# A change to a kernel

A Trainium2 kernel in raw Bass. Each change is traced through the code before it is run; then its result is given, and at the end why.

## The inputs

The reference program's inputs, by name, type and shape:

~~~text
x: float32 [8, 256, 256]
ctx_2048: float32 [8, 64, 256]
mask_Bx1xSxS2_ff0: float32 [8, 1, 256, 64]
mask_BxS2_ik0: int32 [8, 64]
L0_xattn_Wq: float32 [256, 256]
L0_xattn_bq: float32 [256]
L0_xattn_Wk: float32 [256, 64]
L0_xattn_bk: float32 [64]
L0_xattn_Wv: float32 [256, 64]
L0_xattn_bv: float32 [64]
L0_xattn_Wo: float32 [256, 256]
L0_xattn_bo: float32 [256]
L0_xattn_gamma: float32 [256]
L0_xattn_beta: float32 [256]
L1_xattn_q_w: float32 [256, 256]
L1_xattn_q_b: float32 [256]
L1_xattn_kv_w: float32 [256, 512]
L1_xattn_kv_b: float32 [512]
L1_xattn_out_w: float32 [256, 256]
L1_xattn_out_b: float32 [256]
L1_xattn_postnorm_w: float32 [256]
L1_xattn_mlp_w1: float32 [256, 1024]
L1_xattn_mlp_b1: float32 [1024]
L1_xattn_mlp_w2: float32 [1024, 256]
L1_xattn_mlp_b2: float32 [256]
L2_xattn_w_q: float32 [256, 256]
L2_xattn_w_k: float32 [256, 256]
L2_xattn_w_v: float32 [256, 256]
L2_xattn_w_o: float32 [256, 256]
L2_xattn_alpha: float32 []
L3_xattn_ln1_scale: float32 [256]
L3_xattn_ln1_offset: float32 [256]
L3_xattn_wq1: float32 [256, 2048]
L3_xattn_bq1: float32 [2048]
L3_xattn_wk1: float32 [256, 2048]
L3_xattn_bk1: float32 [2048]
L3_xattn_wv1: float32 [256, 2048]
L3_xattn_bv1: float32 [2048]
L3_xattn_wo1: float32 [2048, 256]
L3_xattn_bo1: float32 [256]
L3_xattn_bias_k1: float32 [1, 1, 16, 128]
L3_xattn_bias_v1: float32 [1, 1, 16, 128]
L3_xattn_ln2_scale: float32 [256]
L3_xattn_ln2_offset: float32 [256]
L3_xattn_wq2: float32 [256, 2048]
L3_xattn_bq2: float32 [2048]
L3_xattn_wk2: float32 [256, 2048]
L3_xattn_bk2: float32 [2048]
L3_xattn_wv2: float32 [256, 2048]
L3_xattn_bv2: float32 [2048]
L3_xattn_wo2: float32 [2048, 256]
L3_xattn_bo2: float32 [256]
L3_xattn_bias_k2: float32 [1, 1, 16, 128]
L3_xattn_bias_v2: float32 [1, 1, 16, 128]
L3_xattn_ln_mlp_scale: float32 [256]
L3_xattn_ln_mlp_offset: float32 [256]
L3_xattn_w_fc1: float32 [256, 1024]
L3_xattn_b_fc1: float32 [1024]
L3_xattn_w_fc2: float32 [1024, 256]
L3_xattn_b_fc2: float32 [256]
~~~

## The kernel

This version passes the check below. Parts that the changes do not touch are left out, as marked.

~~~python
from contextlib import ExitStack
import numpy as np
import concourse.bass as bass
from concourse import mybir
F32 = mybir.dt.float32
I32 = mybir.dt.int32
F32R = mybir.dt.float32r
BF16 = mybir.dt.bfloat16
ALU = mybir.AluOpType
ACT = mybir.ActivationFunctionType
X = mybir.AxisListType.X
PARTS = ((0, 0), (0, 1), (1, 0))
# ... lines 13 to 18 left out
P = 128
D = 256
KT = D // P
B = 8
S = 256
SC = 64
QT_B = S // P
NQ = B * QT_B
T = B * S
C = B * SC
HALF = P // 2
H0, G0, D0 = 32, 8, 8
SCALE0 = float(1.0 / np.sqrt(np.float32(D0)))
EPS0 = 1e-6
H1, D1 = 16, 16
QUADS, PIECES, UNITS = H1 // 4, 5, 2 * H1
# ... lines 35 to 42 left out
QC = CH // P
# ... lines 44 to 58 left out
W0 = dict(wq=(0, 512), wk=(512, 512), wo=(1024, 512), wv=(1536, 128))
# ... lines 60 to 65 left out
        self.sem, self.steps, self.per, self.k = sem(name), list(steps), len(steps), 0
        assert len(set(self.steps)) == self.per, name
    def now(self, i, step):
        return (i + 1) * self.per + (self.steps.index(step) + 1)
# ... lines 70 to 79 left out
        self.sem, self.per, self.seed = sem(name), per, per + 1
        owned.append(self)
    def at(self, i, k=0):
# ... lines 83 to 87 left out
        self.sem, self.per, self.seed = earlier.sem, per, earlier.end(iterations)
# ... lines 89 to 93 left out
def build(nc, io, out):
    ctx = ExitStack()
    with ctx:
# ... lines 97 to 100 left out
        ps = ctx.enter_context(nc.psum_tensor("ps", [P, 8, 512], F32))
# ... lines 102 to 107 left out
        ident = cst[:, 0:P]
        def const(name, k=0):
            return cst[:, CONST[name][0] + k:CONST[name][0] + k + 1]
        def pvec(name, kt):
            c = VECS.index(name) * KT + kt
            return vec[:, c:c + 1]
# ... lines 114 to 116 left out
        def prow(name):
            k = ROWS.index(name)
            return row1[:, k, :] if k < len(ROWS) - 3 else row3[:, k - (len(ROWS) - 3), :]
        def wt(tile, cols, name):
            a, n = cols[name]
            return tile[:, a:a + n].rearrange("p (k n) -> p k n", k=KT)
        upto2 = ExitStack()
        row1 = sb("row1", [P, len(ROWS) - 3, D], where=upto2)
        early = ExitStack()
        xT = sb("xT", [P, KT, T], where=early)
# ... lines 127 to 132 left out
        w0 = sb("w0", [P, 1664], where=l0)
# ... lines 134 to 138 left out
        qp0 = [sb(f"qp0_{n}", [P, KT, S], F32R, where=l0) for n in ("high", "low")]
        kp0 = [sb(f"kp0_{n}", [P, KT, 4 * SC], F32R, where=l0) for n in ("high", "low")]
        p0 = [sb(f"p0_{u}", [P, 1024], where=l0) for u in range(4)]
        mx0 = [sb(f"mx0_{u}", [P, H0 // 2], where=l0) for u in range(4)]
        pT0 = [sb(f"pT0_{t}", [P, 8, P], where=l0) for t in range(2)]
        oT0 = [sb(f"oT0_{t}", [P, 2 * P], where=l0) for t in range(2)]
        ri0 = sb("ri0", [P, H0], where=l0)
        ao0 = sb("ao0", [P, D], where=l0)
        aoT0 = sb("aoT0", [P, KT, P], where=l0)
        xb0 = [sb(f"xb0_{t}", [P, D], where=l0) for t in range(2)]
        y0 = sb("y0", [P, D], where=l0)
        st0 = sb("st0", [P, 6], where=l0)
        mv0 = [sb(f"mv0_{t}", [P, 4], where=l0) for t in range(2)]
        xn0 = [sb(f"xn0_{t}", [P, D], where=l0) for t in range(2)]
        xg0 = sb("xg0", [P, D], where=l0)
# ... lines 154 to 169 left out
        t1 = {n: sb(f"{n}1", [P, KT, S], where=l1) for n in "qk"}
        pt1 = {n: [sb(f"{n}p1_{t}", [P, 3, KT, S], BF16, where=l1) for t in range(2)] for n in "qk"}
        oz1 = sb("oz1", [3 * H1, KEYS1], BF16, where=l1)
        l1p = ExitStack()
        tc1 = sb("tc1", [P, KT, C], where=l1p)
        pc1 = sb("pc1", [P, 3, KT, C], BF16, where=l1p)
# ... lines 176 to 183 left out
            part = lambda name, shape: [sb(f"{name}{m}_{c}", shape, F32R, where=where) for c in ("high", "low")]
# ... lines 185 to 224 left out
        cp3 = [sb(f"cp3_{n}", [P, KT, C], F32R, where=prep) for n in ("high", "low")]
        wh3 = [sb(f"wh3_{t}", [P, SPLIT], F32R, where=prep) for t in range(2)]
        wl3 = [sb(f"wl3_{t}", [P, SPLIT], F32R, where=prep) for t in range(2)]
        kh = [sb(f"kh_{n}", [P, C], F32R, where=prep) for n in ("high", "low")]
        vh = [sb(f"vh_{n}", [P, C], F32R, where=prep) for n in ("high", "low")]
# ... lines 230 to 258 left out
        pdv = Steps(sem, "prep_dve", ["ones", "k0", "v0", "m1", "v1"])
# ... lines 260 to 265 left out
        E0 = tallies("l0_pe", own_pe, q=1, scores=4, turned_a=4, turned_b=4, values=4, heads=4, heads_turned=2, projected=2, normed_turned=2)
        A0 = tallies("l0_act", own_act, q_high=1, heads_out=4, weights=4, high=4, heads_turned=2, normed_turned=2)
        D0t = tallies("l0_dve", own_dve, q_low=1, masked=4, maxima=4, inverse=2, heads=2, sums=2, stats=2,
                      mean=2, eps=2, normed=2)
        G0s = tallies("l0_pool", own_pool, k_high=1, k_low=1, shifted=4, root=2, scaled=2, rows=2, bias=2)
        E1 = tallies("l1_pe", own_pe, k_ctx=1, q=1, k=1, v=1, scores=UNITS, max_turned=1, pieces=QUADS * PIECES, heads=QUADS,
                     heads_back=2, heads_turned=1, projected=1, normed_turned=1)
        A1 = tallies("l1_act", own_act, q=1, k=1, q_high=1, k_high=1, v=1, max_high=1, weights=QUADS * PIECES, heads=QUADS,
                     heads_turned=1, normed_turned=1, k_ctx=1, k_ctx_high=1)
        D1t = tallies("l1_dve", own_dve, maxima=UNITS, max_low=1, inverse=2, heads=2, sums=1, squares=2,
                      mean=1, normed=1)
        G1 = tallies("l1_pool", own_pool, k_ctx_rest=1, k_ctx_mid=1, k_ctx_low=1, rows=2, values_zero=2, values_ones=2, q_rest=1, k_rest=1, q_mid=1, k_mid=1, q_low=1, k_low=1, values=1,
# ... lines 278 to 288 left out
        DM = [mlp_counts(D1t, B, h_low=("maxima", FT), wa_low=("inverse", 4), wb_high=("squares", 4), x_high=("sums", 1),
                         stats=("heads", QC), mean=("mean", QC), eps=("normed", QC), normed=("max_low", QC))]
        DM[0].update(mlp_counts(G1, B, first=("k_ctx_rest", QC), rows=("k_ctx_mid", QC)))
        GM = [mlp_counts(G1, B, x_low=("q_low", 1), wb_low=("k_low", 4), root=("root", QC), xb=("bias", QC))]
        for of, steps in ((EM, dict(up=FT, down=QC, turned=QC)), (AM, dict(gelu=FT, h_high=FT, xc=QC, wa_high=4)),
                          (DM, dict(h_low=FT, wa_low=4, wb_high=4, x_high=1, stats=QC, mean=QC, eps=QC, normed=QC, first=QC, rows=QC)),
                          (GM, dict(x_low=1, wb_low=4, root=QC, xb=QC))):
# ... lines 296 to 298 left out
        E2 = mlp_counts(E1, B, keys=("q", 1), keys_q=("k", 1), values=("v", 1), values_out=("max_turned", 2), turned=("pieces", 1),
                        scores=("heads_turned", 1), weights_turned=("projected", 1), out=("normed_turned", 1))
# ... lines 301 to 312 left out
        E3 = tallies("attn_pe", own_pe, normed=2, scores=2, turned_a=2, turned_b=2, turned_bias=2, out=2)
# ... lines 314 to 320 left out
        def feed(a, i, k):
            s = 2 * i + k - FEED
            if not a or s < 0:
                return []
            out = [("N", s), ("A", s)] if s < QC else []
            out += [("T", s - 1), ("a", s - 1)] if 1 <= s <= QC else []
            out += [("X", 0)] if s == QC else []
            out += [("x", 0)] if s == QC + 1 else []
            out += [("C", s - QC), ("c", s - QC)] if QC <= s < QC + 4 else []
            return out
        def settle(eng):
            eng.nop(nofuse=True)
        q_parts = nc.dram_tensor("q_parts", (B, 3 * KT, P, S), BF16, kind="Internal").ap()
        bias_rows = nc.dram_tensor("bias_rows", (2, H3, BIAS_ROWS, C), BF16, kind="Internal").ap()
        k_parts = nc.dram_tensor("k_parts", (B, 3 * KT, P, KEYS1), BF16, kind="Internal").ap()
# ... lines 336 to 347 stand in the diff
                "T P U P U t V P U P U W P U h J w j P U P U P U P U P U U V M h m r").split()
        assert [SLOT.count(x) for x in "UPVh"] == [UNITS, QUADS * PIECES, QUADS, QUADS]
        OF_BATCH = dict(U=1, P=0, Q=3, K=3, W=1, T=-1, J=-1, N=-2, M=1, q=3, k=3, w=1, t=-1, j=-1, n=-2, m=1, r=-1,
                        B0=-1, B1=-1, b0=-1, b1=-1)
        EARLY = 2
        SLOTS = range(EARLY - 3, B + 2)
        def slot(n):
            out = []
            for at, step in enumerate(SLOT):
                k = SLOT[:at].count(step)
                if step in "Vh":
                    quad = QUADS * n + k - 1
# ... lines 360 to 389 left out
            def wait(t, i, k=0):
                sp.wait_ge(t.sem, t.at(i, k))
                settle(sp)
# ... lines 393 to 478 left out
        def _(pe):
            mm, tr = nc.tensor.matmul, nc.tensor.transpose
# ... lines 481 to 497 left out
            last.then_inc(ppe.sem, ppe.did("v0"))
            pe.wait_ge(dma_k, 32)
            pe.wait_ge(dma_xT0, 16)
            def wait(t, i, k=0):
                pe.wait_ge(t.sem, t.at(i, k))
            def keys_ctx1():
                pe.wait_ge(dma_w1, 16)
                for mt in range(KT):
                    for kt in range(KT):
                        last = mm(ps[:, 4 + mt, :], wt(w1, W1, "wk")[:, kt, mt * P:(mt + 1) * P], cT[:, kt, :],
                                  start=kt == 0, stop=kt == KT - 1)
                last.then_inc(E1["k_ctx"].sem, 1)
            def queries0(i):
                for mt in range(KT):
                    for kt in range(KT):
                        last = mm(ps[:, 7, mt * S:(mt + 1) * S], wt(w0, W0, "wq")[:, kt, mt * P:(mt + 1) * P],
                                  xT[:, kt, bass.ds(i * S, S)], start=kt == 0, stop=kt == KT - 1)
                last.then_inc(E0["q"].sem, 1)
            def scores0(i, u):
# ... lines 517 to 526 left out
                last.then_inc(E0["scores"].sem, 1)
            def turn0(i, u):
                wait(A0["weights"], i, u)
                wait(A0["high"], i, u - 1)
                for half, name in ((0, "a"), (1, "b")):
                    if half:
                        wait(A0["heads_out"], i, u - 1)
                    for n in range(4):
                        blk = 4 * half + n
                        last = tr(ps[:, 4 + half, n * P:(n + 1) * P], p0[u][:, blk * P:(blk + 1) * P], ident)
                    last.then_inc(E0[f"turned_{name}"].sem, 1)
            def values0(i, u):
                wait(A0["high"], i, u)
                for c in range(2):
                    for j in range(4):
                        blk = 8 * (u % 2) + 4 * c + j
                        g = 4 * ((blk // 2) % 2) + blk // 4
                        last = mm(ps[32 * j:32 * j + 32, 5, c * P:(c + 1) * P],
                                  vbd[:, i * G0 + g, :, :].rearrange("p h d -> p (h d)"), pT0[u % 2][:, 4 * c + j, :], start=True, stop=True)
                last.then_inc(E0["values"].sem, 1)
            def heads0(i, k):
                wait(A0["heads_out"], i, k)
                if k % 2 == 0:
                    wait(D0t["heads"], i, k // 2 - 1)
# ... lines 551 to 588 stand in the diff
                        x = xT[:, kt, i * S:(i + 1) * S]
                        lhs, rhs = ((x[:, half * P:(half + 1) * P], wt(w1, W1, "wv")[:, kt, :]) if name == "v" else
                                    (wt(w1, W1, "w" + name)[:, kt, half * P:(half + 1) * P], x))
                        last = mm(ps[:, bank, half * S:(half + 1) * S], lhs, rhs, start=kt == 0, stop=kt == KT - 1)
                last.then_inc(E1[name].sem, 1)
            def early1(i):
                wait(D0t["masked"], B - 1, 2 + i)
                project1(i, "q", 2 * i)
                project1(i, "k", 2 * i + 1)
            def values_ctx1():
                wait(A1["q"], EARLY - 1)
                wait(A1["k"], EARLY - 1)
                for b in range(B):
                    for hf in range(2):
                        for kt in range(KT):
                            last = mm(ps[HALF * hf:HALF * (hf + 1), b // 2, (b % 2) * D:(b % 2 + 1) * D],
# ... lines 605 to 631 stand in the diff
                    pe.wait_ge(dma_rows, 9 * 16)
                    wait(G1["mask"], i)
                wait(D1t["maxima"], i, u - 2)
                if i == 0 and u < 2:
                    pe.wait_ge(pdv.sem, pdv.now(0, "v1"))
                h, t = u // 2, u % 2
                mm(ps[:, u % 2, 0:KEYS1], qs1[i % 3][0:MASK_ROW + 1, h, t * P:(t + 1) * P], ks1[i % 3][0:MASK_ROW + 1, h, :],
                   start=True, stop=True).then_inc(E1["scores"].sem, 1)
            def piece1(i, p):
                g, r = p // PIECES, p % PIECES
                if p == 0:
                    pe.wait_ge(dma_max, 64 * (i + 1))
                    if i == 0:
                        pe.wait_ge(pdv.sem, pdv.now(0, "v1"))
                wait(A1["weights"], i, p - 3)
# ... lines 647 to 669 left out
                last.then_inc(E1["heads"].sem, 1)
# ... lines 671 to 686 left out
                last.then_inc(E1["projected"].sem, 1)
# ... lines 688 to 752 left out
                last.then_inc(EM[1]["turned"].sem, 1)
# ... lines 754 to 801 left out
                    last.then_inc(E2["turned"].sem, 1)
# ... lines 803 to 808 left out
                    last.then_inc(E2["scores"].sem, 1)
# ... lines 810 to 818 left out
            def mlp_down(m, w, i, first):
# ... lines 820 to 822 left out
                for f in range(FT):
# ... lines 824 to 831 left out
                    for t in tiles:
                        high, low = (h[:, f, t * P:(t + 1) * P] for h in w["h"])
# ... lines 834 to 842 left out
                            pe.wait_ge(D3t["rows"].sem, attn_end(D3t["rows"], 1))
# ... lines 844 to 848 left out
            pe.wait_ge(A1["normed_turned"].sem, A1["normed_turned"].end(B))
            pe.wait_ge(D1t["normed"].sem, D1t["normed"].end(B))
# ... lines 851 to 876 left out
                last.then_inc(EH["scores"].sem, 1)
# ... lines 878 to 901 left out
                last.then_inc(EH["bias"].sem, 1)
# ... lines 903 to 920 left out
            def attend(a):
                def wait(t, i, k):
                    pe.wait_ge(t.sem, t.at(i, k + a * B * t.per))
# ... lines 924 to 930 left out
                    last.then_inc(E3["normed"].sem, 1)
                def scores(i, k, first=False):
# ... lines 933 to 950 left out
                    last.then_inc(E3["scores"].sem, 1)
                def turn(i, k):
# ... lines 953 to 1002 left out
                    pe.wait_ge(D3t["rows"].sem, attn_end(D3t["rows"], 0))
# ... lines 1004 to 1011 left out
            pe.wait_ge(D3t["shifted_bias"].sem, attn_end(D3t["shifted_bias"], 1))
            mlp_products(1, m3)
        @block.scalar
        def _(act):
            def copy(o, x, bias=0.0, scale=1.0):
                return nc.scalar.activation(o, x, ACT.Identity, bias=bias, scale=scale)
            def exp(o, x, bias=0.0, scale=1.0):
                return nc.scalar.activation(o, x, ACT.Exp, bias=bias, scale=scale)
            for s in own_act:
                act.sem_inc(s.sem, s.seed)
            def wait(t, i, k=0):
                act.wait_ge(t.sem, t.at(i, k))
# ... lines 1024 to 1042 stand in the diff
            def own1(i, kind, bank):
                wait(E1[kind], i)
                if i:
                    wait(G1[f"{kind}_low"], i - 1)
                for mt in range(KT):
                    last = copy(t1[kind][:, mt, :], ps[:, bank, mt * S:(mt + 1) * S], bias=pvec(f"L1_b{kind}", mt))
                last.then_inc(A1[kind].sem, 1)
                wait(A1[kind], i)
                if i >= 2:
                    act.wait_ge(dma_part[i % 2], 32 * (i // 2))
                copy(pt1[kind][i % 2][:, 0, :, :], t1[kind][:, :, :]).then_inc(A1[f"{kind}_high"].sem, 1)
# ... lines 1054 to 1102 stand in the diff
                wait(E1["pieces"], i, p)
                if quad >= 2:
                    wait(E1["heads"], i, g - 2)
                exp(pT1[quad % 2][r][:, :], ps[:, 2 + (QUADS * PIECES * i + p) % 3, :], scale=SCALE1).then_inc(A1["weights"].sem, 1)
            def heads1(i, g):
                wait(E1["heads"], i, g)
                if i and g == 0:
                    wait(E1["heads_back"], i - 1, 1)
                copy(oT1[:, g, :], ps[:, 5, 0:S]).then_inc(A1["heads"].sem, 1)
            def columns1(step, i, bank, o, **scaled):
                wait(E1[step], i)
                for kt in range(KT):
                    last = copy(o(kt), ps[:, bank, kt * S:(kt + 1) * S], **{name: pvec(v, kt) for name, v in scaled.items()})
                last.then_inc(A1[step].sem, 1)
            def values1(i):
                wait(E1["v"], i)
                if i >= 2:
                    wait(E1["heads"], i - 2, QUADS - 1)
                if i == 0:
                    wait(G1["values_ones"], 0, 1)
                copy(vt1[i % 2][:, 0:2, :, 0:D1], ps[:, 7, :].rearrange("p (t h d) -> p t h d", t=QT_B, h=H1)
                     ).then_inc(A1["v"].sem, 1)
# ... lines 1125 to 1158 left out
            def move2(move, k):
                if move in "kv":
                    step = "keys" if move == "k" else "values"
# ... lines 1162 to 1178 left out
                         ).then_inc(A2["turned"].sem, 1)
# ... lines 1180 to 1211 left out
            act.wait_ge(E1["normed_turned"].sem, E1["normed_turned"].end(B))
            act.wait_ge(D1t["normed"].sem, D1t["normed"].end(B))
# ... lines 1214 to 1230 left out
                last.then_inc(AH["scores"].sem, 1)
# ... lines 1232 to 1262 left out
                def wait(t, i, k):
                    act.wait_ge(t.sem, t.at(i, k + a * B * t.per))
# ... lines 1265 to 1270 left out
                    last.then_inc(A3["normed"].sem, 1)
# ... lines 1272 to 1295 left out
                                act.wait_ge(E3["scores"].sem, E3["scores"].at(B + 3, 1))
# ... lines 1297 to 1314 left out
                    act.wait_ge(D3t["rows"].sem, attn_end(D3t["rows"], 0))
# ... lines 1316 to 1323 left out
        def _(dve):
# ... lines 1325 to 1329 left out
            def step(s, i, name, ins):
# ... lines 1331 to 1340 left out
            def values0():
                dve.wait_ge(ppe.sem, ppe.now(0, "v0"))
                dve.wait_ge(ppo.sem, ppo.now(0, "zeros"))
                for hf in range(2):
                    v.tensor_scalar(vbd[:, :, hf, 0:D0], ps[:, 6, :].rearrange("p (g d) -> p g d", d=D0),
                                    const("half", hf), None, ALU.mult)
                    last = v.tensor_scalar(vbd[:, :, hf, D0:D0 + 1], ones[:, 0:B * G0].unsqueeze(2), const("half", hf), None, ALU.mult)
                last.then_inc(pdv.sem, pdv.did("v0"))
            def mask_row0():
                v.tensor_scalar(mask1[:, :], maski[:, :], 0.0, MASKED, ALU.is_equal, ALU.mult).then_inc(pdv.sem, pdv.did("m1"))
            def values_ctx1():
                dve.wait_ge(ppe.sem, ppe.now(0, "v1"))
                for e in range(2):
                    heads = vc1[:, :, :, :].rearrange("p b (g e r) d -> p (b g) e r d", e=2, r=2)[:, :, e]
                    v.tensor_scalar(heads[:, :, :, D1:D1 + 1],
                                    const("half", e).unsqueeze(2).unsqueeze(3).broadcast_to([P, B * H1 // 4, 2, 1]),
                                    1.0, None, ALU.mult)
                    last = v.tensor_scalar(heads[:, :, :, 0:D1],
                                           ps[:, 0:4, :].rearrange("p k (g e r d) -> p (k g) e r d", e=2, r=2, d=D1)[:, :, e],
                                           const("half", e), None, ALU.mult)
                last.then_inc(pdv.sem, pdv.did("v1"))
            def wait(t, i, k=0):
                dve.wait_ge(t.sem, t.at(i, k))
            def own(t, i, k, ins):
                ins.then_inc(t.sem, 1)
                dve.wait_ge(t.sem, t.at(i, k))
            def queries0(i):
                wait(A0["q_high"], i)
                for mt in range(KT):
                    last = v.scalar_tensor_tensor(qp0[1][:, mt, :], ps[:, 7, mt * S:(mt + 1) * S], pvec("L0_bq", mt),
                                                  qp0[0][:, mt, :].bitcast(F32), ALU.add, ALU.subtract)
                last.then_inc(D0t["q_low"].sem, 1)
            def maxima0(i, u):
                t, hf = u // 2, u % 2
                wait(E0["scores"], i, u)
                wait(E0["turned_b"], i, u - 4)
                p = p0[u][:, :].rearrange("p (h k) -> p h k", k=SC)
                own(D0t["masked"], i, u, v.tensor_tensor(
# ... lines 1379 to 1434 stand in the diff
                if u == 0 and i >= 2:
                    wait(E1["max_turned"], i - 2)
                v.tensor_reduce(nm1[i % 2][:, t, h:h + 1], ps[:, u % 2, 0:KEYS1], X, ALU.max, negate=True
                                ).then_inc(D1t["maxima"].sem, 1)
            def heads_out1(i, t):
                wait(E1["heads_back"], i, t)
                av = ps[:, 6 + t, :].rearrange("p (h d) -> p h d", h=H1)
                own(D1t["inverse"], i, t, v.reciprocal(ri1[:, t, :].unsqueeze(2), av[:, :, D1:D1 + 1]))
                if i:
                    wait(E1["heads_turned"], i - 1)
                v.tensor_tensor(ao1[:, t, :].rearrange("p (h d) -> p h d", h=H1), av[:, :, 0:D1],
                                ri1[:, t, :].unsqueeze(2).broadcast_to([P, H1, D1]), ALU.mult).then_inc(D1t["heads"].sem, 1)
            def residual1(i):
                wait(E1["projected"], i)
                wait(G1["bias"], i)
                own(D1t["sums"], i, 0, v.tensor_tensor(y1[:, :, :], ps[:, 6, :].rearrange("p (t n) -> p t n", t=QT_B), xb1[:, :, :],
                                                       ALU.add))
# ... lines 1452 to 1454 left out
                v.tensor_scalar(ms1[:, 1, :], ms1[:, 0, :], 1.0 / D, EPS1, ALU.mult, ALU.add).then_inc(D1t["mean"].sem, 1)
# ... lines 1456 to 1461 left out
                last.then_inc(D1t["normed"].sem, 1)
# ... lines 1463 to 1487 left out
                v.tensor_scalar(mv[:, 2:3], mv[:, 1:2], EPS3, None, ALU.add).then_inc(DM[1]["eps"].sem, 1)
# ... lines 1489 to 1491 left out
                                ).then_inc(DM[1]["normed"].sem, 1)
# ... lines 1493 to 1509 left out
                    v.reciprocal(sm[:, 2:3], sm[:, 1:2]).then_inc(D2["inverse"].sem, 1)
# ... lines 1511 to 1513 left out
                    v.scalar_tensor_tensor(xr[:, k, :], ps[:, 1, 0:D], sm[:, 2:3], xr[:, k, :], ALU.mult, ALU.add).then_inc(D2["rows"].sem, 1)
# ... lines 1515 to 1546 left out
                        own(DM[m]["first"], i, t, v.tensor_tensor(rows, ps[:, 2 + t, 0:D], w["xb"][t % 2][:, :], ALU.add))
                        v.tensor_tensor(rows, ps[:, 2 + t, D:2 * D], rows, ALU.add).then_inc(DM[m]["rows"].sem, 1)
# ... lines 1549 to 1613 left out
            def attend(a):
                def wait(t, i, k):
                    dve.wait_ge(t.sem, t.at(i, k + a * B * t.per))
# ... lines 1617 to 1621 left out
                def stats(i, k):
# ... lines 1623 to 1627 left out
                    v.tensor_scalar(mv[:, 2:3], mv[:, 1:2], EPS3, None, ALU.add).then_inc(D3t["eps"].sem, 1)
# ... lines 1629 to 1633 left out
                                    ).then_inc(D3t["normed"].sem, 1)
# ... lines 1635 to 1645 left out
                def inverse(i, k):
# ... lines 1647 to 1656 left out
                    v.tensor_tensor(rows(i, k), ps[:, 7, 0:D], xb3[k % 2][:, :], ALU.add).then_inc(D3t["rows"].sem, 1)
# ... lines 1658 to 1678 left out
                def early():
# ... lines 1680 to 1708 left out
        def _(pool):
# ... lines 1710 to 1716 left out
            def root(dst, src):
                return g.tensor_tensor(dst, src, const("minus_half"), ALU.pow)
            def xq(i, t):
                return xr[:, bass.ds(2 * i + t, 1), :].rearrange("p o n -> p (o n)")
            def wait(t, i, k=0):
                pool.wait_ge(t.sem, t.at(i, k))
            def alone1(t, i, k, ins):
                ins.then_inc(t.sem, 1)
                wait(t, i, k)
                settle(pool)
            def parts1(i, kind):
                x, parts = t1[kind][:, :, :], pt1[kind][i % 2]
                wait(A1[f"{kind}_high"], i)
                alone1(G1[f"{kind}_rest"], i, 0, g.tensor_tensor(x, x, parts[:, 0, :, :], ALU.subtract))
                alone1(G1[f"{kind}_mid"], i, 0, g.tensor_copy(parts[:, 1, :, :], x))
                g.tensor_tensor(parts[:, 2, :, :], x, parts[:, 1, :, :], ALU.subtract).then_inc(G1[f"{kind}_low"].sem, 1)
            def keys0(i):
                wait(E0["scores"], i, -1)
                settle(pool)
                k = kbd[:, :, bass.ds(i, 1), :].rearrange("p k o n -> p k (o n)")
                g.tensor_copy(kp0[0][:, :, :], k).then_inc(G0s["k_high"].sem, 1)
                wait(G0s["k_high"], i)
                settle(pool)
                g.tensor_tensor(kp0[1][:, :, :], k, kp0[0][:, :, :].bitcast(F32), ALU.subtract).then_inc(G0s["k_low"].sem, 1)
            def shift0(i, u):
# ... lines 1742 to 1807 stand in the diff
                else:
                    pool.wait_ge(pdv.sem, pdv.now(0, "v1"))
                g.tensor_copy(vt1[i % 2][:, 2, :, 0:D1 + 1], vc1[:, i, :, :]).then_inc(G1["values"].sem, 1)
            def mask_row1(i, *own_work):
                if i >= 3:
                    wait(E1["pieces"], i - 3, QUADS * PIECES - 1)
                wait(*own_work)
                settle(pool)
                alone1(G1["mask"], i, 0, g.tensor_copy(
                    ks1[i % 3][MASK_ROW:MASK_ROW + 1, :, S:KEYS1],
                    mask1[MASK_ROW:MASK_ROW + 1, i * SC:(i + 1) * SC].unsqueeze(1).broadcast_to([1, H1, SC])))
            def bias1(i):
                if i:
                    wait(D1t["sums"], i - 1)
                g.tensor_tensor(xb1[:, :, :], xr[:, QT_B * i:QT_B * (i + 1), :], prow("L1_bo").unsqueeze(1).broadcast_to([P, QT_B, D]),
                                ALU.add).then_inc(G1["bias"].sem, 1)
            def root1(i):
                wait(D1t["mean"], i)
                g.tensor_tensor(ms1[:, 2, :], ms1[:, 1, :], const("minus_half").broadcast_to([P, QT_B]), ALU.pow
                                ).then_inc(G1["root"].sem, 1)
# ... lines 1828 to 1850 left out
                root(mvm[t % 2][:, 3:4], mvm[t % 2][:, 2:3]).then_inc(GM[1]["root"].sem, 1)
            def mlp_input_low(m, w, i):
                wait(DM[m]["x_high"], i)
                high, low = w["x"][i % 2]
# ... lines 1855 to 1875 left out
            pool.wait_ge(E1["normed_turned"].sem, E1["normed_turned"].end(B))
            pool.wait_ge(D1t["normed"].sem, D1t["normed"].end(B))
            pool.wait_ge(A1["normed_turned"].sem, A1["normed_turned"].end(B))
# ... lines 1879 to 1884 left out
            def attend(a):
                def wait(t, i, k):
                    pool.wait_ge(t.sem, t.at(i, k + a * B * t.per))
                def root3(i, k):
                    wait(D3t["eps"], i, k)
                    root(mv3[k % 2][:, 3:4], mv3[k % 2][:, 2:3]).then_inc(G3["root"].sem, 1)
# ... lines 1891 to 1896 left out
                def bias(i, k):
                    wait(D3t["rows"], i, k - 2)
                    settle(pool)
                    g.tensor_tensor(xb3[k % 2][:, :], xq(i, k), prow(f"bo{a + 1}"), ALU.add).then_inc(G3["bias"].sem, 1)
# ... lines 1901 to 1933 left out
                    pool.wait_ge(DM[0]["rows"].sem, DM[0]["rows"].end(NCH))
# ... lines 1935 to 1938 left out
                    pool.wait_ge(D3t["rows"].sem, attn_end(D3t["rows"], 0))
# ... lines 1940 to 1948 left out
def kernel(**inputs):
# ... lines 1950 to 1975 left out
    def heads(n):
# ... lines 1977 to 2013 left out
~~~

## The check

Each version is built for the chip and then run in the instruction-level simulator with its race detector on. The run must end, and the outputs must be finite and agree with the reference within bounds. A version can fail by a data race, a semaphore race, a deadlock, NaN or inf, wrong values, a read of memory that it has not written, or a refusal by the build. The simulator fills memory that was never written with NaN and refuses most reads of bytes that still belong to an earlier tile.

## Change 1, to the kernel above

~~~diff
--- before.py
+++ after.py
@@ -336,12 +336,14 @@
         x_rows = io["x"].rearrange("b (t p) d -> p (b t) d", p=P)
         out_rows = out.rearrange("b (t p) d -> p (b t) d", p=P)
         block = ctx.enter_context(nc.Block())
-        def tail0(slot, first, after):
-            if slot % 2 == 0:
-                of = dict(sums=slot // 2 - 2, heads=slot // 2 - 1)
-            else:
-                of = dict(turned=slot // 2 - 2, projected=slot // 2 - 1)
-            return {step: k for step, k in of.items() if not (first and k < 0) and not (after and k >= 0)}
+        PER_UNIT, PER_TILE = "STVBCOEM", "HPNYXRG"
+        def steps0(order):
+            for turn in range(-3, B + 3):
+                for word in order.split():
+                    step, per = word[0], 4 if word[0] in PER_UNIT else 2 if word[0] in PER_TILE else 1
+                    n = int(word[1:]) + per * turn
+                    if 0 <= n < per * B:
+                        yield step, n // per, n % per
         def context_place(h):
             return (h // 2) % 2, h % 2
         SLOT = ("U U V U U Q U h U q U K U U k N U n P U P U P U P U P U B0 B1 b0 U P U P U V P U P U b1 P U h "
@@ -551,38 +553,26 @@
                 for c in range(2):
                     last = tr(ps[:, 6, (2 * (k % 2) + c) * P:(2 * (k % 2) + c + 1) * P], oT0[k % 2][:, c * P:(c + 1) * P], ident)
                 last.then_inc(E0["heads"].sem, 1)
-            def turn_rows0(t, i, k, rows, ready, before):
-                wait(ready, i, k)
-                if before:
-                    wait(before, i, k - 1)
+            def normed_turned0(i, c):
+                wait(D0t["normed"], i, c)
+                if c == 0 and i + 2 < B:
+                    wait(D0t["q_low"], i + 2)
                 for kt in range(KT):
-                    last = tr(ps[:, 7, kt * P:(kt + 1) * P], rows[:, kt * P:(kt + 1) * P], ident)
-                last.then_inc(t.sem, 1)
-            def slot0(i, u, first=False, final=False, after=False):
-                k = tail0(u, first, after)
-                if not after:
-                    turn0(i, u)
-                if not (first and u == 0) and not (after and u):
-                    heads0(i, u - 1)
-                if "turned" in k:
-                    if u == 1 and not (final or after):
-                        wait(D0t["q_low"], i + 1)
-                    turn_rows0(E0["normed_turned"], i, k["turned"], xn0[k["turned"] % 2], D0t["normed"], None)
-                if "projected" in k:
-                    turn_rows0(E0["heads_turned"], i, k["projected"], ao0, D0t["heads"], A0["normed_turned"])
-                if not after and not (final and u >= 1):
-                    scores0(i + (u >= 1), (u + 3) % 4)
-                if not after:
-                    values0(i, u)
-                if "projected" in k:
-                    wait(A0["heads_turned"], i, k["projected"])
-                    for kt in range(KT):
-                        last = mm(ps[:, 7, 0:D], aoT0[:, kt, :], wt(w0, W0, "wo")[:, kt, :], start=kt == 0, stop=kt == KT - 1)
-                    last.then_inc(E0["projected"].sem, 1)
-                if u == 0 and not (final or after):
-                    if not first:
-                        wait(D0t["sums"], i, -2)
-                    queries0(i + 1)
+                    last = tr(ps[:, 7, kt * P:(kt + 1) * P], xn0[c][:, kt * P:(kt + 1) * P], ident)
+                last.then_inc(E0["normed_turned"].sem, 1)
+            def heads_turned0(i, c):
+                wait(D0t["heads"], i, c)
+                wait(A0["normed_turned"], i, c - 1)
+                if i == c == 0:
+                    wait(D0t["q_low"], 1)
+                for kt in range(KT):
+                    last = tr(ps[:, 7, kt * P:(kt + 1) * P], ao0[:, kt * P:(kt + 1) * P], ident)
+                last.then_inc(E0["heads_turned"].sem, 1)
+            def projected0(i, c):
+                wait(A0["heads_turned"], i, c)
+                for kt in range(KT):
+                    last = mm(ps[:, 7, 0:D], aoT0[:, kt, :], wt(w0, W0, "wo")[:, kt, :], start=kt == 0, stop=kt == KT - 1)
+                last.then_inc(E0["projected"].sem, 1)
             def project1(i, name, bank):
                 for half in range(2):
                     for kt in range(KT):
@@ -605,27 +595,37 @@
                                       cT[:, kt, b * SC:(b + 1) * SC], wt(w1, W1, "wv")[:, kt, :],
                                       start=kt == 0, stop=kt == KT - 1)
                 last.then_inc(ppe.sem, ppe.did("v1"))
-            queries0(0)
-            keys_ctx1()
-            scores0(0, 0)
-            scores0(0, 1)
-            scores0(0, 2)
-            pe.wait_ge(dma_xT, 16)
-            wait(A1["k_ctx"], 0)
-            pe.wait_ge(pdv.sem, pdv.now(0, "v0"))
-            for u in range(4):
-                slot0(0, u, first=True)
-            for i in range(1, B - 1):
-                for u in range(4):
-                    slot0(i, u)
-            for u in range(4):
-                slot0(B - 1, u, final=True)
-                if 1 <= u < 1 + EARLY:
-                    early1(u - 1)
-            for u in range(4):
-                slot0(B, u, after=True)
-                if u == 1:
-                    values_ctx1()
+            for step, i, k in steps0("T1 N-2 S4 V1 H-1 S5 P-1 B0 B1 T2 S6 V2 N-1 T3 H0 S7 V3 P0 T4 Q2 B2 V4 B3"):
+                if step == "Q":
+                    if i == 1:
+                        wait(D0t["q_low"], 0)
+                        pe.wait_ge(dma_xT, 16)
+                    elif i:
+                        wait(D0t["sums"], i - 2, 0)
+                    queries0(i)
+                    if i == 0:
+                        keys_ctx1()
+                elif step == "S":
+                    scores0(i, k)
+                elif step == "T":
+                    if i == k == 0:
+                        wait(A1["k_ctx"], 0)
+                        pe.wait_ge(pdv.sem, pdv.now(0, "v0"))
+                    turn0(i, k)
+                elif step == "V":
+                    values0(i, k)
+                    if i == B - 1 and 1 <= k < 1 + EARLY:
+                        early1(k - 1)
+                    elif i == B - 1 and k == 1 + EARLY:
+                        values_ctx1()
+                elif step == "B":
+                    heads0(i, k)
+                elif step == "H":
+                    heads_turned0(i, k)
+                elif step == "P":
+                    projected0(i, k)
+                elif step == "N":
+                    normed_turned0(i, k)
             def unit1(i, u):
                 if u == 0:
                     pe.wait_ge(dma_stack[i % 3], STACK_DMAS * 16 * (i // 3 + 1))
@@ -1024,19 +1024,17 @@
             act.dma_start(mask0[:, :, :], io["mask0"].rearrange("b o (t p) k -> p (b o t) k", p=P)).then_inc(dma_m, 16)
             act.dma_start(maski[:, :], io["mask1"].partition_broadcast(P)).then_inc(dma_m, 16)
             act.wait_ge(dma_k, 32)
-            wait(E0["q"], 0)
-            for mt in range(KT):
-                last = copy(qp0[0][:, mt, :], ps[:, 7, mt * S:(mt + 1) * S], bias=pvec("L0_bq", mt))
-            last.then_inc(A0["q_high"].sem, 1)
-            act.wait_ge(dma_xT, 16)
-            wait(E1["k_ctx"], 0)
-            for mt in range(KT):
-                last = copy(tc1[:, mt, :], ps[:, 4 + mt, :], bias=pvec("L1_bk", mt))
-            last.then_inc(A1["k_ctx"].sem, 1)
-            wait(A1["k_ctx"], 0)
-            copy(pc1[:, 0, :, :], tc1[:, :, :]).then_inc(A1["k_ctx_high"].sem, 1)
+            def keys_ctx1():
+                act.wait_ge(dma_xT, 16)
+                wait(E1["k_ctx"], 0)
+                for mt in range(KT):
+                    last = copy(tc1[:, mt, :], ps[:, 4 + mt, :], bias=pvec("L1_bk", mt))
+                last.then_inc(A1["k_ctx"].sem, 1)
+                wait(A1["k_ctx"], 0)
+                copy(pc1[:, 0, :, :], tc1[:, :, :]).then_inc(A1["k_ctx_high"].sem, 1)
             def queries0(i):
                 wait(E0["q"], i)
+                wait(E0["scores"], i, -1)
                 for mt in range(KT):
                     last = copy(qp0[0][:, mt, :], ps[:, 7, mt * S:(mt + 1) * S], bias=pvec("L0_bq", mt))
                 last.then_inc(A0["q_high"].sem, 1)
@@ -1054,49 +1052,46 @@
             def weights0(i, u):
                 wait(G0s["shifted"], i, u)
                 exp(p0[u][:, :], p0[u][:, :]).then_inc(A0["weights"].sem, 1)
-            def slot0(i, u, first=False, final=False, after=False):
-                k = tail0(u, first, after)
-                if not after:
-                    wait(E0["values"], i, u - 2)
-                    for half, name in ((0, "a"), (1, "b")):
-                        wait(E0[f"turned_{name}"], i, u)
-                        last = copy(pT0[u % 2][:, 4 * half:4 * half + 4, :], ps[:, 4 + half, :].rearrange("p (k n) -> p k n", k=4))
-                    last.then_inc(A0["high"].sem, 1)
-                if "turned" in k:
-                    c = k["turned"]
-                    wait(E0["normed_turned"], i, c)
-                    for kt in range(KT):
-                        last = copy(xT[:, kt, bass.ds(i * S + c * P, P)], ps[:, 7, kt * P:(kt + 1) * P],
-                                    pvec("L0_beta", kt), pvec("L0_gamma", kt))
-                    last.then_inc(A0["normed_turned"].sem, 1)
-                if "projected" in k:
-                    c = k["projected"]
-                    wait(E0["heads_turned"], i, c)
-                    wait(E0["projected"], i, c - 1)
-                    for kt in range(KT):
-                        last = copy(aoT0[:, kt, :], ps[:, 7, kt * P:(kt + 1) * P], bias=pvec("L0_bv", kt))
-                    last.then_inc(A0["heads_turned"].sem, 1)
-                if not after and not (final and u == 3):
-                    weights0(i + (u == 3), (u + 1) % 4)
-                if not after:
-                    wait(E0["values"], i, u)
-                    wait(E0["heads"], i, u - 2)
-                    copy(oT0[u % 2][:, :], ps[:, 5, 0:2 * P]).then_inc(A0["heads_out"].sem, 1)
-                if u == 0 and not (final or after):
-                    queries0(i + 1)
-            weights0(0, 0)
-            for u in range(4):
-                slot0(0, u, first=True)
-            for i in range(1, B - 1):
-                for u in range(4):
-                    slot0(i, u)
-            for u in range(4):
-                slot0(B - 1, u, final=True)
-                if 1 <= u < 1 + EARLY:
-                    own1(u - 1, "q", 2 * u - 2)
-                    own1(u - 1, "k", 2 * u - 1)
-            for u in range(4):
-                slot0(B, u, after=True)
+            def turned0(i, u):
+                wait(E0["values"], i, u - 2)
+                for half, name in ((0, "a"), (1, "b")):
+                    wait(E0[f"turned_{name}"], i, u)
+                    last = copy(pT0[u % 2][:, 4 * half:4 * half + 4, :], ps[:, 4 + half, :].rearrange("p (k n) -> p k n", k=4))
+                last.then_inc(A0["high"].sem, 1)
+            def heads_out0(i, u):
+                wait(E0["values"], i, u)
+                wait(E0["heads"], i, u - 2)
+                copy(oT0[u % 2][:, :], ps[:, 5, 0:2 * P]).then_inc(A0["heads_out"].sem, 1)
+            def normed_columns0(i, c):
+                wait(E0["normed_turned"], i, c)
+                for kt in range(KT):
+                    last = copy(xT[:, kt, bass.ds(i * S + c * P, P)], ps[:, 7, kt * P:(kt + 1) * P],
+                                pvec("L0_beta", kt), pvec("L0_gamma", kt))
+                last.then_inc(A0["normed_turned"].sem, 1)
+            def heads_columns0(i, c):
+                wait(E0["heads_turned"], i, c)
+                wait(E0["projected"], i, c - 1)
+                for kt in range(KT):
+                    last = copy(aoT0[:, kt, :], ps[:, 7, kt * P:(kt + 1) * P], bias=pvec("L0_bv", kt))
+                last.then_inc(A0["heads_turned"].sem, 1)
+            for step, i, k in steps0("Q1 O0 C1 N-2 H-1 O1 E2 C2 E3 O2 N-1 C3 H0 E4 O3 E5 C4"):
+                if step == "Q":
+                    queries0(i)
+                    if i == 0:
+                        keys_ctx1()
+                elif step == "C":
+                    turned0(i, k)
+                elif step == "E":
+                    weights0(i, k)
+                elif step == "O":
+                    heads_out0(i, k)
+                    if i == B - 1 and 1 <= k < 1 + EARLY:
+                        own1(k - 1, "q", 2 * k - 2)
+                        own1(k - 1, "k", 2 * k - 1)
+                elif step == "N":
+                    normed_columns0(i, k)
+                elif step == "H":
+                    heads_columns0(i, k)
             def weights1(i, p):
                 g, r = p // PIECES, p % PIECES
                 quad = QUADS * i + g
@@ -1379,56 +1374,48 @@
                     p, ps[:, 2 * hf:2 * hf + 2, :].rearrange("p j (h k) -> p (j h) k", k=SC),
                     mask0[:, bass.ds(2 * i + t, 1), :].broadcast_to([P, H0 // 2, SC]), ALU.add))
                 v.tensor_reduce(mx0[u][:, :], p, X, ALU.max).then_inc(D0t["maxima"].sem, 1)
-            def slot0(i, u, first=False, final=False, after=False):
-                k = tail0(u, first, after)
-                if not after and not (final and u >= 2):
-                    maxima0(i + (u >= 2), (u + 2) % 4)
-                if "sums" in k:
-                    c = k["sums"]
-                    t = c % 2
-                    wait(E0["projected"], i, c)
-                    wait(G0s["bias"], i, c)
-                    own(D0t["sums"], i, c, v.tensor_tensor(y0[:, :], ps[:, 7, 0:D], xb0[t][:, :], ALU.add))
-                    own(D0t["stats"], i, c, v.bn_stats(st0[:, :], y0[:, :]))
-                    settle(dve)
-                    own(D0t["mean"], i, c, v.bn_aggr(mv0[t][:, 0:2], st0[:, :]))
-                    v.tensor_scalar(mv0[t][:, 2:3], mv0[t][:, 1:2], EPS0, None, ALU.add).then_inc(D0t["eps"].sem, 1)
-                if "sums" in k:
-                    wait(G0s["root"], i, c)
-                    wait(E0["normed_turned"], i, c - 2)
-                    wait(G0s["scaled"], i, c - 2)
-                    v.tensor_scalar(xn0[t][:, :], y0[:, :], mv0[t][:, 0:1], mv0[t][:, 3:4], ALU.subtract, ALU.mult
-                                    ).then_inc(D0t["normed"].sem, 1)
-                if "heads" in k:
-                    c = k["heads"]
-                    wait(E0["heads"], i, 2 * c + 1)
-                    av = ps[:, 6, :].rearrange("p (h d) -> p h d", d=2 * D0)
-                    own(D0t["inverse"], i, c, v.reciprocal(ri0[:, :].unsqueeze(2), av[:, :, D0:D0 + 1]))
-                    wait(E0["heads_turned"], i, c - 1)
-                    for kt in range(KT):
-                        last = v.tensor_tensor(
-                            ao0[:, kt * P:(kt + 1) * P].rearrange("p (j h d) -> p j h d", j=4, h=4),
-                            av[:, :, 0:D0].rearrange("p (j k h) d -> p j k h d", j=4, k=2)[:, :, kt],
-                            ri0[:, :].rearrange("p (j k h) -> p j k h", j=4, k=2)[:, :, kt].unsqueeze(3).broadcast_to([P, 4, 4, D0]),
-                            ALU.mult)
-                    last.then_inc(D0t["heads"].sem, 1)
-                if u == 0 and not (final or after):
-                    queries0(i + 1)
-            queries0(0)
-            values0()
-            dve.wait_ge(dma_m, 32)
-            maxima0(0, 0)
-            maxima0(0, 1)
-            mask_row0()
-            for u in range(4):
-                slot0(0, u, first=True)
-            for i in range(1, B - 1):
-                for u in range(4):
-                    slot0(i, u)
-            for u in range(4):
-                slot0(B - 1, u, final=True)
-            for u in range(4):
-                slot0(B, u, after=True)
+            def sums0(i, c):
+                wait(E0["projected"], i, c)
+                wait(G0s["bias"], i, c)
+                own(D0t["sums"], i, c, v.tensor_tensor(y0[:, :], ps[:, 7, 0:D], xb0[c][:, :], ALU.add))
+                own(D0t["stats"], i, c, v.bn_stats(st0[:, :], y0[:, :]))
+                settle(dve)
+                own(D0t["mean"], i, c, v.bn_aggr(mv0[c][:, 0:2], st0[:, :]))
+                v.tensor_scalar(mv0[c][:, 2:3], mv0[c][:, 1:2], EPS0, None, ALU.add).then_inc(D0t["eps"].sem, 1)
+            def normed0(i, c):
+                wait(G0s["root"], i, c)
+                wait(E0["normed_turned"], i, c - 2)
+                wait(G0s["scaled"], i, c - 2)
+                v.tensor_scalar(xn0[c][:, :], y0[:, :], mv0[c][:, 0:1], mv0[c][:, 3:4], ALU.subtract, ALU.mult
+                                ).then_inc(D0t["normed"].sem, 1)
+            def heads0(i, c):
+                wait(E0["heads"], i, 2 * c + 1)
+                av = ps[:, 6, :].rearrange("p (h d) -> p h d", d=2 * D0)
+                own(D0t["inverse"], i, c, v.reciprocal(ri0[:, :].unsqueeze(2), av[:, :, D0:D0 + 1]))
+                wait(E0["heads_turned"], i, c - 1)
+                for kt in range(KT):
+                    last = v.tensor_tensor(
+                        ao0[:, kt * P:(kt + 1) * P].rearrange("p (j h d) -> p j h d", j=4, h=4),
+                        av[:, :, 0:D0].rearrange("p (j k h) d -> p j k h d", j=4, k=2)[:, :, kt],
+                        ri0[:, :].rearrange("p (j k h) -> p j k h", j=4, k=2)[:, :, kt].unsqueeze(3).broadcast_to([P, 4, 4, D0]),
+                        ALU.mult)
+                last.then_inc(D0t["heads"].sem, 1)
+            for step, i, k in steps0("N-2 Q1 H-1 M4 Y-1 H0 N-1 M5 M6 Y0 M7"):
+                if step == "Q":
+                    queries0(i)
+                    if i == 0:
+                        values0()
+                        dve.wait_ge(dma_m, 32)
+                elif step == "M":
+                    maxima0(i, k)
+                    if i == 0 and k == 3:
+                        mask_row0()
+                elif step == "H":
+                    heads0(i, k)
+                elif step == "Y":
+                    sums0(i, k)
+                elif step == "N":
+                    normed0(i, k)
             def maxima1(i, u):
                 h, t = u // 2, u % 2
                 wait(E1["scores"], i, u)
@@ -1742,66 +1729,59 @@
                 wait(D0t["maxima"], i, u)
                 p = p0[u][:, :].rearrange("p (h k) -> p h k", k=SC)
                 g.tensor_tensor(p, p, mx0[u][:, :].unsqueeze(2).broadcast_to([P, H0 // 2, SC]), ALU.subtract).then_inc(G0s["shifted"].sem, 1)
-            def slot0(i, u, first=False, final=False, after=False):
-                k = tail0(u, first, after)
-                if u == 1 and not (final or after):
-                    keys0(i + 1)
-                if not after and not (final and u >= 2):
-                    shift0(i + (u >= 2), (u + 2) % 4)
-                if "sums" in k:
-                    c = k["sums"]
-                    wait(D0t["eps"], i, c)
-                    root(mv0[c % 2][:, 3:4], mv0[c % 2][:, 2:3]).then_inc(G0s["root"].sem, 1)
-                if "turned" in k:
-                    c = k["turned"]
-                    wait(D0t["normed"], i, c)
-                    wait(G0s["rows"], i, c - 1)
-                    g.tensor_tensor(xg0[:, :], xn0[c % 2][:, :], prow("L0_gamma"), ALU.mult).then_inc(G0s["scaled"].sem, 1)
-                    wait(G0s["scaled"], i, c)
-                    settle(pool)
-                    g.tensor_tensor(xq(i, c), xg0[:, :], prow("L0_beta"), ALU.add).then_inc(G0s["rows"].sem, 1)
-                if "projected" in k:
-                    c = k["projected"]
-                    wait(D0t["sums"], i, c - 2)
-                    settle(pool)
-                    g.tensor_tensor(xb0[c % 2][:, :], xq(i, c), prow("L0_bo"), ALU.add).then_inc(G0s["bias"].sem, 1)
+            def keys_ctx1():
+                wait(A1["k_ctx_high"], 0)
+                g.tensor_tensor(tc1[:, :, :], tc1[:, :, :], pc1[:, 0, :, :], ALU.subtract).then_inc(G1["k_ctx_rest"].sem, 1)
+                wait(G1["k_ctx_rest"], 0)
+                settle(pool)
+                g.tensor_copy(pc1[:, 1, :, :], tc1[:, :, :]).then_inc(G1["k_ctx_mid"].sem, 1)
+                wait(G1["k_ctx_mid"], 0)
+                settle(pool)
+                g.tensor_tensor(pc1[:, 2, :, :], tc1[:, :, :], pc1[:, 1, :, :], ALU.subtract).then_inc(G1["k_ctx_low"].sem, 1)
+            def rows0(i, c):
+                wait(D0t["normed"], i, c)
+                wait(G0s["rows"], i, c - 1)
+                g.tensor_tensor(xg0[:, :], xn0[c][:, :], prow("L0_gamma"), ALU.mult).then_inc(G0s["scaled"].sem, 1)
+                wait(G0s["scaled"], i, c)
+                settle(pool)
+                g.tensor_tensor(xq(i, c), xg0[:, :], prow("L0_beta"), ALU.add).then_inc(G0s["rows"].sem, 1)
+            def bias0(i, c):
+                wait(D0t["sums"], i, c - 2)
+                settle(pool)
+                g.tensor_tensor(xb0[c][:, :], xq(i, c), prow("L0_bo"), ALU.add).then_inc(G0s["bias"].sem, 1)
+            def root0(i, c):
+                wait(D0t["eps"], i, c)
+                root(mv0[c][:, 3:4], mv0[c][:, 2:3]).then_inc(G0s["root"].sem, 1)
             pool.wait_ge(pdv.sem, pdv.now(0, "k0"))
-            keys0(0)
-            wait(A1["k_ctx_high"], 0)
-            g.tensor_tensor(tc1[:, :, :], tc1[:, :, :], pc1[:, 0, :, :], ALU.subtract).then_inc(G1["k_ctx_rest"].sem, 1)
-            wait(G1["k_ctx_rest"], 0)
-            settle(pool)
-            g.tensor_copy(pc1[:, 1, :, :], tc1[:, :, :]).then_inc(G1["k_ctx_mid"].sem, 1)
-            wait(G1["k_ctx_mid"], 0)
-            settle(pool)
-            g.tensor_tensor(pc1[:, 2, :, :], tc1[:, :, :], pc1[:, 1, :, :], ALU.subtract).then_inc(G1["k_ctx_low"].sem, 1)
-            shift0(0, 0)
-            shift0(0, 1)
-            pool.wait_ge(dma_x, 16)
-            pool.wait_ge(dma_rowv, 48)
-            for u in range(4):
-                slot0(0, u, first=True)
-            for i in range(1, B - 1):
-                for u in range(4):
-                    slot0(i, u)
-            for u in range(4):
-                slot0(B - 1, u, final=True)
-                if u == 0:
-                    settle(pool)
-                    alone1(G1["rows"], 0, 0, g.memset(oz1[0:2 * H1, :], 1.0))
-                    alone1(G1["rows"], 0, 1, g.memset(oz1[2 * H1:3 * H1, :], 0.0))
-                if u == 2:
-                    settle(pool)
-                    parts1(0, "q")
-                    settle(pool)
-                    parts1(0, "k")
-            for u in range(4):
-                slot0(B, u, after=True)
-                if u == 1:
-                    settle(pool)
-                    parts1(1, "q")
-                    settle(pool)
-                    parts1(1, "k")
+            for step, i, k in steps0("R-2 G-4 K1 M2 X0 G-3 M3 R-1 M4 M5 X1"):
+                if step == "K":
+                    keys0(i)
+                    if i == 0:
+                        keys_ctx1()
+                elif step == "M":
+                    shift0(i, k)
+                    if i == 0 and k == 1:
+                        pool.wait_ge(dma_x, 16)
+                        pool.wait_ge(dma_rowv, 48)
+                    if i == B - 1 and k == 2:
+                        settle(pool)
+                        alone1(G1["rows"], 0, 0, g.memset(oz1[0:2 * H1, :], 1.0))
+                        alone1(G1["rows"], 0, 1, g.memset(oz1[2 * H1:3 * H1, :], 0.0))
+                    if i == B - 1 and k == 3:
+                        settle(pool)
+                        parts1(0, "q")
+                elif step == "R":
+                    root0(i, k)
+                    if i == B - 1:
+                        settle(pool)
+                        parts1(k, "qk"[1 - k])
+                        settle(pool)
+                    if i == B - 1 and k == 1:
+                        parts1(1, "k")
+                elif step == "G":
+                    rows0(i, k)
+                elif step == "X":
+                    bias0(i, k)
             def values1(i):
                 if i >= 2:
                     wait(E1["heads"], i - 2, QUADS - 1)
~~~

### Trace

1. The hunks, in the diff's order.
 - `tail0` becomes `steps0(order)`: each engine walks a word list, with n = number + per·turn and turn from -3 to B+2.
 - PE: `slot0` splits into T, V, B, H, P, N, S and Q steps. It touches banks 0-3 (scores), 4/5 (turns, values), 6 (heads) and 7 (queries, tails). `early1` and `values_ctx1` hang on V steps.
 - ACT: `keys_ctx1`, C, O, N, H, E steps; `queries0` gains `wait(E0["scores"], i, -1)`; `own1` hangs on O steps.
 - DVE: `sums0` and `normed0` are split apart, plus H, M and Q steps (`y0`, `mv0`, `xn0`, `ao0`).
 - Pool: `rows0`, `bias0`, `root0`, `keys0`, `shift0`; the `oz1` memsets and `parts1` calls hang on M and R steps.

2. First trips, expanded with flat indices.
 - PE: Q0 with keys, S0 S1 S2 S3 T0 Q1 V0; then T1 S4 V1 S5 B0 B1 T2 S6 V2 T3 H0 S7 V3 P0 T4 Q2 B2 V4 B3; then T5 N0 S8 V5 H1 and so on.
 - ACT: Q0, keys, E0 E1 C0; then Q1 O0 C1 O1 E2 C2 E3 O2 C3 H0 E4 O3 E5 C4.
 - DVE: Q0, values, M0-M3; then Q1 M4 H0 M5 M6 Y0 M7; then N0 Q2 H1 M8 Y1 H2 N1.
 - Pool: K0, keys, M0 M1; then K1 M2 X0 M3 M4 M5 X1; then R0 K2 M6 X2 M7 R1.

3. Does bank 7 hold a live value when PE overwrites it?
 - Its PE order is Q0 Q1 H0 P0 Q2 N0 H1 P1 N1 H2 P2 Q3.
 - Q1 waits `D0t["q_low"], 0`. H0 waits `D0t["q_low"], 1`. P0 waits `A0["heads_turned"]`. Q2 waits `D0t["sums"], 0, 0`. N0 waits `D0t["q_low"], 2`. H1 waits `A0["normed_turned"]` of tile 0.
 - N1 waits normed 1, and DVE issues that after Y1, which read P1 and was waited on through `own`. Every reuse has its wait.

4. Is `qp0` overwritten while scores still read it? S4-S7 read batch 1. ACT's Q2 follows `wait(E0["scores"], 2, -1)`, which is S7, and DVE's low part waits `A0["q_high"]`. The new wait closes it. The waits inside `scores0` are left out.

5. Does the split of sums and normed let `y0` be lost? DVE issues Y0, then N0, then Y1, and N1 before Y2, and `sums0` first waits `E0["projected"]` of its own tile: PE issues P1 behind its N0 and P2 behind its N1, which wait `D0t["normed"]` of tiles 0 and 1, so the single `y0` is always read before its next write. `xn0[0]` at N2 waits `E0["normed_turned"]` of tile 0 and `G0s["scaled"]` of tile 0. Pool's G0 comes in turn 2 after R2, which needs only eps 2 from Y2 in turn 1, so N2 is not blocked by it.

6. First-turn dependences. T2 needs E2, which needs shift M2, already fed by M2 on DVE. H0 on DVE needs B1, which PE issues before S6. T4 needs E4 and O3, and ACT places both before C4. Q2 needs Y0, which needs P0 and X0, both earlier. Turn 0 advances, and a middle turn repeats it with N and H13-like words added.

7. Last batch: B = 8, units 28-31, tiles 14 and 15.
 - PE, turn 7: T29 N12 V29 [`early1(0)`] H13 P13 B28 B29 T30 V30 [`early1(1)`] N13 T31 H14 V31 [`values_ctx1`] P14 B30 B31.
 - ACT, turn 7: O28 C29 N12 H13 O29 [`own1(0,·)`] E30 C30 E31 O30 [`own1(1,·)`] N13 C31 H14 O31.
 - Pool, turn 7: R12 G10 M30 [`oz1` memsets] X14 G11 M31 [`parts1(0,"q")`] R13 X15. Turn 8: R14 [`parts1(0,"k")`] G12 G13 R15 [`parts1(1,"q")`, `parts1(1,"k")`].
 - DVE, turn 7: N12 H13 Y13 H14 N13 Y14. M30 and M31 were issued in turn 6.

8. Can `early1` start? `wait(D0t["masked"], B - 1, 2 + i)` needs M30 and M31, done by turn 6. Both calls proceed, and banks 0-3 are free of scores.

9. What does ACT's `own1(1, "k", 3)`, issued after O30, wait on?
 - It runs `wait(E1["k"], 1)`, met by `early1(1)`, and, as i is 1, `wait(G1["k_low"], 0)`.
 - In the printed code G1's `k_low` rises only in `parts1`. For batch 0 that is `parts1(0, "k")`.
 - The new Pool loop issues it as `parts1(k, "qk"[1 - k])` at the R step with i = 7, k = 0, which is R14, after `root0(7, 0)`.
 - The old loop issued it in slot u == 2 of batch B-1, before any root of tile 14.

10. What does R14 need?
 - `wait(D0t["eps"], 7, 0)` comes from Y14. `sums0(7, 0)` first runs `wait(E0["projected"], 7, 0)`, which is P14 on PE.
 - P14 runs `wait(A0["heads_turned"], 7, 0)`, and it is behind H14 on PE. `heads_turned0(7, 0)` runs `wait(A0["normed_turned"], 7, -1)`, which is tile 13.
 - ACT increments that in N13, the next step after `own1(1, "k", 3)` in its list.

11. The ring is thus: ACT at `G1["k_low"]` 0 → Pool's R14 → DVE's Y14 → PE's P14 behind H14 → ACT's N13 behind the same `own1`. Could a seed or extra count meet the wait? The seed stands for iterations before 0, and `at(0)` asks for batch 0's own increment; the body of `at` is left out. Queues are strict FIFO on ACT, so N13 cannot pass.

12. A second ring does not depend on N13. `values_ctx1` after V31 runs `wait(A1["k"], EARLY - 1)`, which is `own1(1, "k")`, and PE issues it before P14. The same Pool step R14 needs P14. `own1(1, "q")` is not in the ring: `parts1(0, "q")` follows M31, which needs only maxima 31.

13. Weighing: the early turns, bank 7, `qp0` and the `y0` reuse are all ordered by printed waits, apart from the waits inside `scores0`, which are left out, and no race or unwritten read was found before the last batch. The cycle of steps 9-11 is fixed by program order, so it occurs on every schedule. The forecast is that the four engines stop in the last turn of layer 0.

Verdict before the run: it deadlocks (chance of passing: 3 in 100).

### Result

The version deadlocked.

~~~text
DeadlockException: Deadlock detected!
simulate(): machine quiescent with 47 timeline(s) still parked — deadlock:
  core 0 I-11715: parked on SemWait { wait: SyncWait { sync_type: semaphore, id: 126, ant_name: Some("l0_pe_projected"), wait_mode: sem_ge_imm, wait_value: Some(18), wait_reg: None }, receive_overhead_ns: 11 }
  core 0 I-14924: parked on SemWait { wait: SyncWait { sync_type: semaphore, id: 142, ant_name: Some("l0_dve_eps"), wait_mode: sem_ge_imm, wait_value: Some(18), wait_reg: None }, receive_overhead_ns: 35 }
  core 0 I-2000: parked on SemWait { wait: SyncWait { sync_type: semaphore, id: 133, ant_name: Some("l0_act_normed_turned"), wait_mode: sem_ge_imm, wait_value: Some(17), wait_reg: None }, receive_overhead_ns: 29 }
[cut]
~~~

## Trying a fix

Steps 9-12 found this fault. The message's `l0_pe_projected` 18 and `l0_dve_eps` 18 fit tile 14, `l0_act_normed_turned` 17 fits tile 13; the rest is cut. The repair must issue `parts1(0, "k")` before R14; directly after `parts1(0, "q")` its inputs already exist.

~~~diff
--- before.py
+++ after.py
@@ -1771,11 +1771,12 @@
                         settle(pool)
                         parts1(0, "q")
+                        settle(pool)
+                        parts1(0, "k")
                 elif step == "R":
                     root0(i, k)
-                    if i == B - 1:
+                    if i == B - 1 and k == 1:
                         settle(pool)
-                        parts1(k, "qk"[1 - k])
+                        parts1(1, "q")
                         settle(pool)
-                    if i == B - 1 and k == 1:
                         parts1(1, "k")
                 elif step == "G":
~~~

`parts1(0, "k")` now needs only `own1(0, "k")`, which ACT issues after O29, before it waits for any of this work. ACT then passes `own1(1, "k", 3)` and reaches N13; H14, P14, Y14 and R14 follow. Each part is still made once, so no count moves. R13 now waits behind both parts of batch 0, which no later tile feeds. The remaining risk is a race or a left-out wait that the deadlock hid. Chance of passing: 88 in 100.

The patched version passed the check.

The pass confirms that the ring is gone and no hidden race showed; the patched version was not run on a chip. The patch cures the fault. It gives up the spread of batch 0's key split to R14. "its inputs already exist" is not assured: nothing ahead of `parts1(0, "k")` on Pool waits for `k_high` of batch 0, and `parts1(0, "q")` waits only for `q_high`, so `wait(A1[f"{kind}_high"], i)` may still hold Pool there, harmlessly. Batch 1's two splits run at R15 in the same order as before the patch.

## Why change 1 failed

Rule, from the code: a wait's producer must not depend on work queued behind that wait. The old Pool loop kept it by running both `parts1(0, ...)` calls in slot u == 2 of batch B - 1, before tile 14's root. The Trainium skill's page on debugging hangs names unsatisfiable semaphore waits as a cause of hangs. A chip would hang likewise (not run).

The trace in hindsight. The forecast was right. Steps 9 to 11 decided it, and they hold, but "the last turn" in step 13 is loose: ACT, DVE and PE stop in turn 7 and Pool in turn 8, and their lists still hold steps after that. Step 11 inferred the body of `at`, which is left out; the parked waits fit that reading. Step 4 left the waits in `scores0` open. The second ring of step 12, through `values_ctx1`, stands in the failing code, but PE had already stopped at H14, which it issues before V31. The patched version lacks it too, because `k_low` of batch 0 now comes after M31 and before R13.

To carry over. When per-engine step lists are reordered and extra work is hung on their steps, follow each hung-on wait to its producer's new place, and check that neither that producer nor anything queued ahead of it needs, directly or through other engines, a step the waiting engine issues later.
